# A change to a kernel

A Trainium2 kernel in raw Bass. Each change is traced through the code before it is run; then its result is given, and at the end why.

## The inputs

The reference program's inputs, by name, type and shape:

~~~text
L0_attn_x: float32 [8, 1024, 256]
L0_attn_W_in: float32 [256, 512]
L0_attn_b_in: float32 [512]
L0_attn_conv_w: float32 [256, 1, 4]
L0_attn_conv_b: float32 [256]
L0_attn_W_bc: float32 [256, 32]
L0_attn_b_bc: float32 [32]
L0_attn_W_dt: float32 [256, 256]
L0_attn_b_dt: float32 [256]
L0_attn_A_log: float32 [256, 16]
L0_attn_D: float32 [256]
L0_attn_W_out: float32 [256, 256]
L0_attn_b_out: float32 [256]
L0_attn_ln_g: float32 [256]
L0_attn_ln_b: float32 [256]
L0_ffn_gate_w: float32 [256, 8]
L0_ffn_w1: float32 [8, 256, 512]
L0_ffn_b1: float32 [8, 512]
L0_ffn_ln1_g: float32 [8, 512]
L0_ffn_ln1_b: float32 [8, 512]
L0_ffn_w2: float32 [8, 512, 256]
L0_ffn_b2: float32 [8, 256]
L0_ffn_ln_g: float32 [256]
L0_ffn_ln_b: float32 [256]
~~~

## The kernel

This version passes the check below. Parts that the changes do not touch are left out, as marked.

~~~python
import numpy as np
import concourse.bass as bass
from concourse import mybir
from contextlib import ExitStack, contextmanager
ALU = mybir.AluOpType
ACT = mybir.ActivationFunctionType
AX = mybir.AxisListType
F32 = mybir.dt.float32
BF16 = mybir.dt.bfloat16
I32 = mybir.dt.int32
BATCH, SEQ, DIM, STATE, TAPS = 8, 1024, 256, 16, 4
EXPERTS, HIDDEN = 8, 512
P = 128
EPS = 1e-5
KD = DIM // P
KH = HIDDEN // P
TOKENS = BATCH * SEQ
TILES = TOKENS // P
CHUNK = 512
TPC = CHUNK // P
CHUNKS = TOKENS // CHUNK
PAIRS = STATE // 2
SORTED = 2 * TILES + EXPERTS
LAG = 2
FFN_TURNS = SORTED + LAG
MAMBA_TURNS = CHUNKS * PAIRS
LOADED = FFN_TURNS + 2
GROUP = 8
TURNS = TILES // GROUP
PARTS = 3
BC = 2 * STATE
TASKS = ["ssm0", "ssm1", "gate0", "bc", "dt0", "dt1", "gate1", None]
CONV_TURN = TASKS.index("ssm1") + 1
DT_TAKEN = TASKS.index("dt1") + 1
END_BUFS = 4
CONSTS = 21
class Chain:
    def __init__(self, eng, sem):
        self.eng, self.sem, self.base, self.n = eng, sem, 0, 0
    def mark(self, ins):
        ins.then_inc(self.sem, 1)
        self.n += 1
    def wait(self):
        self.eng.wait_ge(self.sem, self.base + self.n)
    @contextmanager
    def turn(self, i, turns, per_turn):
        base, n = self.base, self.n
        self.base, self.n = base + n + i * per_turn, 0
        yield
        assert self.n == per_turn, (self.n, per_turn)
        self.base, self.n = base, n + turns * per_turn
def build_program(nc, x, W_in, b_in, conv_w, conv_b, W_bc, b_bc, W_dt, b_dt, A_log, D_skip, W_out, b_out,
                  ln_g, ln_b, gate_w, w1, b1, ln1_g, ln1_b, w2, b2, fln_g, fln_b, out):
    x = x.rearrange("b t d -> (b t) d")
    out = out.rearrange("b t d -> (b t) d")
    xnT_d = nc.dram_tensor("xnT_d", [CHUNKS + 2, P, KD * CHUNK], F32).ap()
    sorted_x = nc.dram_tensor("sorted_x", [LOADED * P, DIM], F32).ap()
    sorted_y = nc.dram_tensor("sorted_y", [FFN_TURNS * P, DIM], F32).ap()
    mamba_d = nc.dram_tensor("mamba_d", [TOKENS + CHUNK, DIM], F32).ap()
    b1_parts_d = nc.dram_tensor("b1_parts_d", [PARTS, EXPERTS * HIDDEN], BF16).ap()
    b2_parts_d = nc.dram_tensor("b2_parts_d", [PARTS, EXPERTS * DIM], BF16).ap()
    ctx = ExitStack()
    with ctx:
        def sb(name, shape, dt=F32):
            return ctx.enter_context(nc.sbuf_tensor(name, shape, dt))
        def pb(name, shape):
            return ctx.enter_context(nc.psum_tensor(name, shape, F32))
        def sem(name):
            return ctx.enter_context(nc.semaphore(name))
        w1_sb = sb("w1_sb", [P, EXPERTS, KD, HIDDEN])
        w2_sb = sb("w2_sb", [P, EXPERTS, KH, DIM])
        g1_T = sb("g1_T", [P, EXPERTS * KH])
        be1_T = sb("be1_T", [P, EXPERTS * KH])
        b1_rows = sb("b1_rows", [PARTS, EXPERTS, HIDDEN], BF16)
        b2_rows = sb("b2_rows", [PARTS, EXPERTS, DIM], BF16)
        gate_sb = sb("gate_sb", [P, KD, EXPERTS])
        W_in_sb = sb("W_in_sb", [P, KD, 2 * DIM])
        W_dt_sb = sb("W_dt_sb", [P, KD, DIM])
        W_out_sb = sb("W_out_sb", [P, KD, DIM])
        W_bc_sb = sb("W_bc_sb", [P, KD, PARTS, BC])
        b_in_sb = sb("b_in_sb", [P, 2 * KD])
        conv_w_sb = sb("conv_w_sb", [P, KD, TAPS])
        conv_b_sb = sb("conv_b_sb", [P, KD])
        b_dt_sb = sb("b_dt_sb", [P, KD])
# ... lines 85 to 89 left out
        before = sb("before", [P, P])
# ... lines 91 to 105 left out
            def __init__(self, tensor, size):
                self.tensor, self.size, self.at = tensor, size, 0
            def take(self, *shape):
                n = int(np.prod(shape))
                v = self.tensor[:, self.at:self.at + n]
                self.at += n
                assert self.at <= self.size, (self.at, self.size)
                if len(shape) == 2:
                    return v.rearrange("p (a b) -> p a b", a=shape[0])
                if len(shape) == 3:
                    return v.rearrange("p (a b c) -> p a b c", a=shape[0], b=shape[1])
                return v
# ... lines 118 to 180 left out
        names = """gate_zero w_small w_mamba w_ffn w_end biases_in pads_found pad_fill b_split b_split_out b_rows_in consts_pool zeros_ready
            zero_fill x_in ve_ready sqrt_ready xn_ready tr_ready T_copied logits_done xT_store0 xT_store1
            scores_ready exp_ready chosen_ready counts_ready placed scattered dve_chain A_exp diag_ready
            xT_loaded ssm_ready gate_ready xpad_free xpad_ready gate_raw gate_done conv_ready xc_ready bc_ready
            bc_taken dt_ready bcp_ready soft_taken soft_exp soft_ready dtx_ready seed_done repB_ready repC_ready
            B_copied exp_done dbx_done scan_done hC_done pair_ready sum_done y_gated out_ready mo_copied mo_stored
            xin_loaded xin_T xT_copied h_ready bn_done var_ready ve_h rstd_ready norm_done hT_done gelu_done
            y_ready y_copied y_stored pool_consts
            e_bias e_xb exn_ready e_chain e_var e_sqrt e_scale e_norm""".split()
        names += [f"{n}{q}" for n in ("ex_in", "ey_in", "e_done", "e_store") for q in range(END_BUFS)]
        S = {n: sem(n) for n in names}
        block = ctx.enter_context(nc.Block())
        def column(v, k):
            return v.rearrange("(k p o) -> k p o", p=P, o=1)[k]
        def everywhere(v):
            return v.rearrange("(a n) -> a n", a=1).to_broadcast([P, v.shape[0]])
# ... lines 197 to 215 left out
        W_SMALL, W_MAMBA = 16 * len(small_loads), 16 * len(mamba_loads)
        W_FFN = 16 * (len(w1_loads) + len(w2_loads) + len(rep_loads))
        @block.sync
        def _(sp):
# ... lines 220 to 255 left out
            def load_tile(t):
                sp.wait_ge(S["xin_T"], t)
                sp.dma_start(xin[:, :], sorted_x[bass.ds(t * P, P), :]).then_inc(S["xin_loaded"], 16)
            def store_tile(u):
                sp.wait_ge(S["y_copied"], u + 1)
                sp.dma_start(sorted_y[bass.ds(u * P, P), :], y_out[:, :]).then_inc(S["y_stored"], 16)
            def load_chunk(g):
                sp.dma_start(xT_in, xnT_d[bass.ds(g, 1)].rearrange("o p (k t) -> p (o k) t", k=KD)).then_inc(S["xT_loaded"], 16)
            def store_mamba(c):
                sp.wait_ge(S["mo_copied"], c + 1)
                sp.dma_start(mamba_d[bass.ds(c * CHUNK, CHUNK), :].rearrange("(q p) d -> p q d", p=P),
                             mo_stage[:, :].rearrange("p (q d) -> p q d", d=DIM)).then_inc(S["mo_stored"], 16)
# ... lines 268 to 274 left out
            with sp.Fori(0, BATCH) as b:
                for half in range(2):
                    for pr in range(PAIRS):
                        c = b * 2 + half
                        u = c * PAIRS + pr
                        load_tile(u + 2)
                        store_tile(u)
                        if pr == 2:
                            store_mamba(c)
                        if pr == TASKS.index("gate1"):
                            sp.wait_ge(S["gate_ready"], 2 * c + 4)
                            load_chunk(c + 2)
# ... lines 287 to 297 left out
            def load_pair(k, q):
                t0 = (k * END_BUFS + q) * (2 * P)
                sp.wait_ge(S[f"e_done{q}"], k + 1)
                sp.dma_start(ex[q], x[bass.ds(t0, 2 * P), :].rearrange("(n p) d -> p n d", p=P)).then_inc(S[f"ex_in{q}"], 16)
                sp.dma_start(emo[q], mamba_d[bass.ds(t0 + CHUNK, 2 * P), :].rearrange("(n p) d -> p n d", p=P)).then_inc(S[f"ex_in{q}"], 16)
            def store_pair(k, q):
                t0 = (k * END_BUFS + q) * (2 * P)
                sp.wait_ge(S[f"e_done{q}"], k + 1 + 1)
                sp.dma_start(out[bass.ds(t0, 2 * P), :].rearrange("(n p) d -> p n d", p=P), eo[q]).then_inc(S[f"e_store{q}"], 16)
# ... lines 307 to 317 left out
        def _(pool):
# ... lines 319 to 349 left out
            for i in range(TILES):
                for k in range(2):
                    pool.indirect_dma_start(
                        out=sorted_x, out_offset=bass.IndirectOffsetOnAxis(ap=place[:, i, k:k + 1], axis=0),
                        in_=xn_all[:, i, :], in_offset=None).then_inc(S["scattered"], 16)
            pool.sem_inc(S["dbx_done"], 2)
            pool.memset(gate_silu[1], 0.0).then_inc(S["gate_zero"], 1)
# ... lines 357 to 359 left out
            def inflow_of(s, n, k, g):
                pool.wait_ge(S["B_copied"], s + 1 + 1)
                pool.wait_ge(S["scan_done"], s + 1)
                if n == 0:
                    pool.wait_ge(S["dtx_ready"], g + 1)
                pool.tensor_tensor(inflow[:, k], dtx, B_rep[:, k].rearrange("p (a t) -> p a t", a=1).to_broadcast([P, KD, CHUNK]),
                                   ALU.mult).then_inc(S["dbx_done"], 1)
            def sum_pair(u, before):
                pool.wait_ge(S["hC_done"], 2 * u + 2)
                pool.wait_ge(S["sum_done"], u + 1)
                pool.tensor_tensor(pair_sum[:, :, :], h_sb[:, 2 * before], h_sb[:, 2 * before + 1], ALU.add
                                   ).then_inc(S["pair_ready"], 1)
            def rstd_of(u):
                pool.wait_ge(S["var_ready"], u + 1)
                pool.tensor_tensor(hve[:, :], hmv[:, 1:2], eps_col[:, :], ALU.add).then_inc(S["ve_h"], 1)
                pool.wait_ge(S["ve_h"], u + 1)
                pool.tensor_tensor(hrs[:, :], hve[:, :], half_neg[:, :], ALU.pow).then_inc(S["rstd_ready"], 1)
            for k in range(2):
                inflow_of(k, k, k, 0)
            with pool.Fori(0, BATCH) as b:
                for half in range(2):
                    for pr in range(PAIRS):
                        c = b * 2 + half
                        s = c * STATE + pr * 2
                        sum_pair(c * PAIRS + pr, 1 - pr % 2)
                        inflow_of(s + 2, (pr * 2 + 2) % STATE, 0, c + 1)
                        rstd_of(c * PAIRS + pr)
                        inflow_of(s + 3, (pr * 2 + 3) % STATE, 1, c + 1)
            sum_pair(MAMBA_TURNS, 1)
# ... lines 389 to 398 left out
            for u in range(TILES // 2):
# ... lines 400 to 402 left out
                for t in range(2):
                    for e, dst in enumerate((ey1, ey2)):
                        pool.indirect_dma_start(
                            out=dst[q][:, t, :], out_offset=None, in_=sorted_y,
                            in_offset=bass.IndirectOffsetOnAxis(ap=place_y[:, 2 * u + t, e:e + 1], axis=0)
                        ).then_inc(S[f"ey_in{q}"], 16)
# ... lines 409 to 413 left out
        def _(act):
# ... lines 415 to 420 left out
            with act.Fori(0, TURNS) as j:
# ... lines 422 to 424 left out
                for q in range(GROUP):
                    half, t = q // TPC, q % TPC
                    if t == 0:
                        act.wait_ge(S[f"xT_store{half}"], j * 16 + 16)
                    act.wait_ge(S["tr_ready"], j * GROUP + q + 1 + 1)
                    nc.scalar.activation(stage_T[half][:, :, t, :], psTr[q % 2][:, 0:KD * P].rearrange("p (k t) -> p k t", k=KD),
                                         ACT.Copy).then_inc(S["T_copied"], 1)
                    if t == TPC - 1:
                        act.wait_ge(S["T_copied"], j * GROUP + q + 1)
                        act.dma_start(xnT_d[bass.ds(j * 2 + half, 1)].rearrange("o p n -> p (o n)"),
                                      stage_T[half].rearrange("p k t n -> p (k t n)")).then_inc(S[f"xT_store{half}"], 16)
            act.wait_ge(S["scores_ready"], 1)
            nc.scalar.activation(probs, scratch, ACT.Exp).then_inc(S["exp_ready"], 1)
# ... lines 438 to 441 left out
            act.wait_ge(S["A_exp"], 2)
            act.sem_inc(S["gelu_done"], 1)
            act.wait_ge(S["gate_zero"], 2)
            act.sem_inc(S["gate_done"], 1)
            def copy_B(s, k):
                act.wait_ge(S["repB_ready"], s + 1)
                act.wait_ge(S["dbx_done"], s + 1)
                nc.scalar.activation(B_rep[:, k], psB[:, :], ACT.Copy).then_inc(S["B_copied"], 1)
            def decay_of(s, n, k, g, par):
                if n == 0:
                    act.wait_ge(S["dtx_ready"], g + 1)
                act.wait_ge(S["scan_done"], s + 1)
                for hd in range(KD):
                    e = nc.scalar.activation(decay[:, k, hd], dt_sb[par][:, hd], ACT.Exp, scale=A_sb[:, hd, n:n + 1])
                e.then_inc(S["exp_done"], 1)
            def copy_xT(t):
                act.wait_ge(S["xin_T"], t + 1)
                nc.scalar.activation(ffn_xT[:, :, :], psX[:, 0:KD * P].rearrange("p (k t) -> p k t", k=KD), ACT.Copy
                                     ).then_inc(S["xT_copied"], 1)
            def copy_y(u, src=psX):
                act.wait_ge(S["y_ready"], u + 1)
                act.wait_ge(S["y_stored"], u * 16 + 16)
                nc.scalar.activation(y_out[:, :], src[:, 0:DIM], ACT.Copy).then_inc(S["y_copied"], 1)
            def expert(u):
                return act.value_load(expert_of[0:1, bass.ds(u - 1 + LAG, 1)], min_val=0, max_val=EXPERTS - 1)
            def gelu(u, e):
                act.wait_ge(S["y_ready"], u + 1)
                act.wait_ge(S["hT_done"], u + 1)
                for k in range(KH):
                    a = nc.scalar.activation(h_T[:, k, :], psT[:, k * P:(k + 1) * P], ACT.Gelu,
                                             scale=g1_T[:, bass.ds(e * KH + k, 1)], bias=be1_T[:, bass.ds(e * KH + k, 1)])
                a.then_inc(S["gelu_done"], 1)
            def take_dt(hd, g, par):
                act.wait_ge(S["dt_ready"], 2 * g + hd + 1)
                nc.scalar.activation(mid[:, hd], psX[:, :], ACT.Abs, bias=b_dt_sb[:, hd:hd + 1])
                nc.scalar.activation(dt_sb[par][:, hd], psX[:, :], ACT.Relu, bias=b_dt_sb[:, hd:hd + 1]
                                     ).then_inc(S["soft_taken"], 1)
            def conv_silu(g):
                act.wait_ge(S["conv_ready"], g + 1)
                nc.scalar.activation(x_conv, mid, ACT.Silu).then_inc(S["xc_ready"], 1)
            def gate_silu_of(g, par):
                act.wait_ge(S["gate_raw"], 2 * g + 2)
                nc.scalar.activation(gate_silu[par], gate_silu[par], ACT.Silu).then_inc(S["gate_done"], 1)
            def soft_exp(g):
                act.wait_ge(S["soft_taken"], 2 * g + 2)
                nc.scalar.activation(mid, mid, ACT.Exp, scale=-1.0).then_inc(S["soft_exp"], 1)
            def soft_ln(g):
                act.wait_ge(S["soft_exp"], g + 1)
                nc.scalar.activation(mid, mid, ACT.Ln, bias=1.0).then_inc(S["soft_ready"], 1)
            conv_silu(0)
            gate_silu_of(0, 0)
            take_dt(0, 0, 0)
            take_dt(1, 0, 0)
            soft_exp(0)
            soft_ln(0)
            for k in range(2):
                copy_B(k, k)
                decay_of(k, k, k, 0, 0)
            copy_xT(0)
            with act.Fori(0, BATCH) as b:
                for half in range(2):
                    for pr in range(PAIRS):
                        c = b * 2 + half
                        u = c * PAIRS + pr
                        s = c * STATE + pr * 2
                        g, ahead = c + 1, 1 - half
                        state = [(pr * 2 + 2 + k) % STATE for k in range(2)]
                        par = half if pr < PAIRS - 1 else ahead
                        e = expert(u)
                        if TASKS[pr - 1] in ("dt0", "dt1"):
                            take_dt(int(TASKS[pr - 1][-1]), g, ahead)
                        copy_B(s + 2, 0)
                        decay_of(s + 2, state[0], 0, g, par)
                        copy_y(u)
                        copy_B(s + 3, 1)
                        copy_xT(u + 1)
                        if pr == DT_TAKEN:
                            soft_exp(g)
                            soft_ln(g)
                        gelu(u, e)
                        if pr == CONV_TURN:
                            act.wait_ge(S["seed_done"], g + 1)
                            conv_silu(g)
                        if pr == PAIRS - 1:
                            gate_silu_of(g, ahead)
                        decay_of(s + 3, state[1], 1, g, par)
            with act.Fori(MAMBA_TURNS, FFN_TURNS) as u:
                copy_xT(u + 1)
                copy_y(u, psC)
                gelu(u, expert(u))
            def normalise_x(k, off):
                q, n = off % END_BUFS, k + off // END_BUFS
                act.wait_ge(S[f"ex_in{q}"], 32 * (n + 1))
                for t in range(2):
                    at = bass.ds((k * END_BUFS + off) * 2 + t, 1)
                    a = nc.scalar.activation(exn[q][:, t, :], ex[q][:, t, :], ACT.Identity, scale=rstd[:, at], bias=shift[:, at])
                a.then_inc(S["exn_ready"], 1)
            def root(k, off):
                q = off % END_BUFS
                act.wait_ge(S["e_var"], k * END_BUFS + off + 1)
                nc.scalar.activation(ers[q], emv[q][:, :, :, 1], ACT.Sqrt, bias=eps_col[:, 0:1]).then_inc(S["e_sqrt"], 1)
            def normalise_sums(k, off):
                q = off % END_BUFS
                act.wait_ge(S["e_scale"], k * END_BUFS + off + 1)
                for t in range(2):
                    for l, v in enumerate((er0, er1)):
                        a = nc.scalar.activation(v[q][:, t, :], v[q][:, t, :], ACT.Identity,
                                                 scale=ers[q][:, t, l:l + 1], bias=enm[q][:, t, l:l + 1])
                a.then_inc(S["e_norm"], 1)
            PAIRS_E = TILES // 2
            normalise_x(0, 0)
            normalise_x(0, 1)
            root(0, 0)
            with act.Fori(0, (PAIRS_E - END_BUFS) // END_BUFS) as k:
                for q in range(END_BUFS):
                    normalise_x(k, q + 2)
                    root(k, q + 1)
                    normalise_sums(k, q)
            for p in range(PAIRS_E - END_BUFS, PAIRS_E):
                if p + 2 < PAIRS_E:
                    normalise_x(0, p + 2)
                if p + 1 < PAIRS_E:
                    root(0, p + 1)
                normalise_sums(0, p)
        @block.tensor
        def _(pe):
            for name, ahead in (("tr_ready", 1), ("sum_done", 1)):
                pe.sem_inc(S[name], ahead)
            pe.wait_ge(S["pool_consts"], CONSTS)
            pe.wait_ge(S["w_small"], W_SMALL)
            def logits_of(j, q):
                t = j * GROUP + q
                pe.wait_ge(S["T_copied"], t + 1)
                for k in range(KD):
                    m = nc.tensor.matmul(psX[:, bass.ds(t * EXPERTS, EXPERTS)], stage_T[q // TPC][:, k, q % TPC, :],
                                         gate_sb[:, k, :], start=(k == 0), stop=(k == KD - 1))
                m.then_inc(S["logits_done"], 1)
# ... lines 579 to 599 left out
            def transpose_x(t):
                pe.wait_ge(S["xin_loaded"], 16 * (t + 1))
                for k in range(KD):
                    m = nc.tensor.transpose(psX[:, k * P:(k + 1) * P], xin[:, k * P:(k + 1) * P], ident[:, :])
                m.then_inc(S["xin_T"], 1)
            def transpose_h(u):
                pe.wait_ge(S["norm_done"], u + 1)
                pe.wait_ge(S["gelu_done"], u + 1)
                for k in range(KH):
                    m = nc.tensor.transpose(psT[:, k * P:(k + 1) * P], h_norm[:, k * P:(k + 1) * P], ident[:, :])
                m.then_inc(S["hT_done"], 1)
            def expert(t):
                return pe.value_load(expert_of[0:1, bass.ds(t + LAG, 1)], min_val=0, max_val=EXPERTS - 1)
            def up(t, e):
                pe.wait_ge(S["xT_copied"], t + 1)
                pe.wait_ge(S["norm_done"], t + 1)
                for k in range(KD):
                    nc.tensor.matmul(psH[:, :], ffn_xT[:, k, :], w1_sb[:, bass.ds(e, 1), k, :].rearrange("p o h -> p (o h)"),
                                     start=(k == 0), stop=False)
                nc.tensor.matmul(psH[:, :], ones_bf[:, :], b1_rows[:, bass.ds(e, 1), :].rearrange("p o h -> p (o h)"),
                                 start=False, stop=True).then_inc(S["h_ready"], 1)
            def down(u, e, taken=None, g=None, dst=psX):
                if taken is not None:
                    wait_taken(taken, g)
                pe.wait_ge(S["xT_copied"], u + 1)
                pe.wait_ge(S["gelu_done"], u + 1)
                for k in range(KH):
                    nc.tensor.matmul(dst[:, 0:DIM], h_T[:, k, :], w2_sb[:, bass.ds(e, 1), k, :].rearrange("p o d -> p (o d)"),
                                     start=(k == 0), stop=False)
                nc.tensor.matmul(dst[:, 0:DIM], ones_bf[:, :], b2_rows[:, bass.ds(e, 1), :].rearrange("p o d -> p (o d)"),
                                 start=False, stop=True).then_inc(S["y_ready"], 1)
            def spread_B(s, n, par, g):
                if n == 0:
                    pe.wait_ge(S["bcp_ready"], g + 1)
                pe.wait_ge(S["B_copied"], s + 1)
                nc.tensor.matmul(psB[:, :], pick[:, n, :], bc_parts[par], start=True, stop=True).then_inc(S["repB_ready"], 1)
            def spread_C(s, n, k, par):
                pe.wait_ge(S["hC_done"], s + 1)
                nc.tensor.matmul(psC[:, k * CHUNK:(k + 1) * CHUNK], pick[:, n + STATE, :], bc_parts[par],
                                 start=True, stop=True).then_inc(S["repC_ready"], 1)
            def add_up(u):
                pe.wait_ge(S["pair_ready"], u + 1 + 1)
                for hd in range(KD):
                    m = nc.tensor.matmul(psY[:, hd * CHUNK:(hd + 1) * CHUNK], ident[:, :], pair_sum[:, hd],
                                         start=False, stop=True, skip_group_check=True)
                m.then_inc(S["sum_done"], 1)
            def seed():
                for hd in range(KD):
                    m = nc.tensor.matmul(psY[:, hd * CHUNK:(hd + 1) * CHUNK], diagD[:, hd, :], x_conv[:, hd], start=True, stop=True)
                m.then_inc(S["seed_done"], 1)
            def project(dst, weights, src, done):
                for k in range(KD):
                    m = nc.tensor.matmul(dst, weights[k], src[:, k], start=(k == 0), stop=(k == KD - 1))
                m.then_inc(S[done], 1)
            def task(name, g):
                hd = int(name[-1]) if name[-1].isdigit() else 0
                if name[:3] == "ssm":
                    pe.wait_ge(S["xT_loaded"], 16 * (g + 1))
                    project(psX[:, :], [W_in_sb[:, k, hd * P:(hd + 1) * P] for k in range(KD)], xT_in, "ssm_ready")
                elif name[:4] == "gate":
                    project(psX[:, :], [W_in_sb[:, k, DIM + hd * P:DIM + (hd + 1) * P] for k in range(KD)], xT_in, "gate_ready")
                elif name == "bc":
                    pe.wait_ge(S["xc_ready"], g + 1)
                    project(psX[0:PARTS * BC, :], [W_bc_sb[:, k, :, :].rearrange("p r n -> p (r n)") for k in range(KD)],
                            x_conv, "bc_ready")
                elif name[:2] == "dt":
                    project(psX[:, :], [W_dt_sb[:, k, hd * P:(hd + 1) * P] for k in range(KD)], x_conv, "dt_ready")
            def wait_taken(name, g):
                sem_of, count = {"ssm0": ("xpad_ready", 2 * g + 1), "ssm1": ("xpad_ready", 2 * g + 2),
                                 "gate0": ("gate_raw", 2 * g + 1), "gate1": ("gate_raw", 2 * g + 2),
                                 "bc": ("bc_taken", g + 1),
                                 "dt0": ("soft_taken", 2 * g + 1), "dt1": ("soft_taken", 2 * g + 2)}[name]
                pe.wait_ge(S[sem_of], count)
            def project_out(c):
                pe.wait_ge(S["y_gated"], c + 1)
                for q in range(TPC):
                    for k in range(KD):
                        m = nc.tensor.matmul(psY[:, q * DIM:(q + 1) * DIM], gated[:, k, q * P:(q + 1) * P], W_out_sb[:, k, :],
                                             start=(k == 0), stop=(k == KD - 1))
                m.then_inc(S["out_ready"], 1)
            order = ["ssm0", "ssm1", "gate0", "gate1", "bc", "dt0", "dt1"]
            for at, name in enumerate(order):
                if at:
                    wait_taken(order[at - 1], 0)
                task(name, 0)
            wait_taken("dt1", 0)
            seed()
            spread_B(0, 0, 0, 0)
            spread_C(0, 0, 0, 0)
            spread_B(1, 1, 0, 0)
            transpose_x(0)
            up(0, expert(0))
            with pe.Fori(0, BATCH) as b:
                for half in range(2):
                    for pr in range(PAIRS):
                        c = b * 2 + half
                        u = c * PAIRS + pr
                        s = c * STATE + pr * 2
                        g, ahead = c + 1, 1 - half
                        state = [(pr * 2 + 2 + k) % STATE for k in range(2)]
                        par = half if pr < PAIRS - 1 else ahead
                        e_down, e_up = expert(u - LAG), expert(u + 1)
                        spread_B(s + 2, state[0], par, g)
                        down(u, e_down, TASKS[pr - 1] if pr > 0 else None, g)
                        transpose_h(u)
                        spread_B(s + 3, state[1], par, g)
                        spread_C(s + 1, pr * 2 + 1, 1, half)
                        pe.wait_ge(S["y_copied"], u + 1)
                        transpose_x(u + 1)
                        if pr == 1:
                            pe.wait_ge(S["mo_copied"], c + 1)
                            seed()
                        add_up(u)
                        spread_C(s + 2, state[0], 0, par)
                        pe.wait_ge(S["xT_copied"], u + 1 + 1)
                        if TASKS[pr] is not None:
                            task(TASKS[pr], g)
                        up(u + 1, e_up)
                        if pr == 0:
                            project_out(c)
            add_up(MAMBA_TURNS)
            project_out(CHUNKS)
            with pe.Fori(MAMBA_TURNS, FFN_TURNS) as u:
                e_down, e_up = expert(u - LAG), expert(u + 1)
                transpose_x(u + 1)
                transpose_h(u)
                pe.wait_ge(S["y_copied"], u)
                down(u, e_down, dst=psC)
                up(u + 1, e_up)
        @block.vector
        def _(dve):
            V = nc.vector
            chain = Chain(dve, S["dve_chain"])
            one = lambda v, shape: v.to_broadcast(shape)
            def hold():
                V.memset(held[:, :], 0.0)
            for name, ahead in (("norm_done", 1), ("scan_done", 2), ("hC_done", 2),
                                *((f"e_done{q}", 1) for q in range(END_BUFS))):
                dve.sem_inc(S[name], ahead)
            dve.wait_ge(S["biases_in"], 32)
            for r in range(PARTS):
                V.tensor_copy(bsplit_bf[:, r, :], bsplit[:, :]).then_inc(S["b_split"], 1)
                dve.wait_ge(S["b_split"], 2 * r + 1)
                if r < PARTS - 1:
                    V.tensor_tensor(bsplit[:, :], bsplit[:, :], bsplit_bf[:, r, :], ALU.subtract).then_inc(S["b_split"], 1)
                    dve.wait_ge(S["b_split"], 2 * r + 2)
            with dve.Fori(0, TURNS) as j:
                with chain.turn(j, TURNS, 2 * GROUP + 1):
                    dve.wait_ge(S["x_in"], 16 * (j + 1) + 16)
                    for q in range(GROUP):
                        chain.mark(V.bn_stats(stats[:, q, :], xn_all[:, bass.ds(j * GROUP + q, 1), :].rearrange("p o d -> p (o d)")))
                    chain.wait()
                    hold()
                    for q in range(GROUP):
                        chain.mark(V.bn_aggr(turn_mv[:, q, :], stats[:, q, :]))
                    chain.wait()
                    V.tensor_copy(mean_var[:, bass.ds(j * GROUP, GROUP), :], turn_mv[:, :, :]).then_inc(S["ve_ready"], 1)
                    dve.wait_ge(S["sqrt_ready"], j + 1)
                    r8 = rstd[:, bass.ds(j * GROUP, GROUP)]
                    chain.mark(V.reciprocal(r8, r8))
                    chain.wait()
                    for q in range(GROUP):
                        t = bass.ds(j * GROUP + q, 1)
                        v = xn_all[:, t, :].rearrange("p o d -> p (o d)")
                        if q == 0:
                            dve.wait_ge(S["tr_ready"], j * GROUP + 1)
                        V.tensor_scalar(xn_turn[:, q, :], v, mean_var[:, t, 0], rstd[:, t], ALU.subtract, ALU.mult
                                        ).then_inc(S["xn_ready"], 1)
                    for q in range(GROUP):
# ... lines 769 to 771 left out
            def step(ins):
                chain.mark(ins)
                chain.wait()
# ... lines 775 to 787 left out
            def choose(top, best):
                step(V.tensor_reduce(best[:, :], probs, AX.X, ALU.max))
                step(V.tensor_tensor(scratch, probs, per_tile(best), ALU.is_ge))
                step(V.tensor_scalar(scratch, scratch, -float(EXPERTS), None, ALU.mult))
                step(V.tensor_tensor(scratch, scratch, per_expert(iota_e), ALU.add))
                step(V.tensor_reduce(t3[:, :], scratch, AX.X, ALU.min))
                step(V.tensor_tensor(top, scratch, per_tile(t3), ALU.is_equal))
            choose(top1, t1)
            step(V.tensor_scalar(scratch, top1, -2.0, None, ALU.mult))
            step(V.tensor_tensor(probs, probs, scratch, ALU.add))
            choose(top2, t2)
# ... lines 799 to 817 left out
            step(V.tensor_tensor(rows_start[:, :], tiles_end[:, :], tiles_of[:, :], ALU.subtract))
            step(V.tensor_scalar(rows_start[:, :], rows_start[:, :], float(P), None, ALU.mult))
            step(V.tensor_tensor(upto, upto, count, ALU.subtract))
            step(V.tensor_tensor(upto, upto, rows_start[:, :].rearrange("p (e o) -> p e o", o=1).to_broadcast([P, EXPERTS, TILES]), ALU.add))
# ... lines 822 to 826 left out
            step(V.tensor_copy(place[:, :, :], place_f[:, :, :]))
            step(V.tensor_scalar(place_f[:, :, :], place_f[:, :, :], float(LAG * P), None, ALU.add))
            step(V.tensor_copy(place_y[:, :, :], place_f[:, :, :]))
            shape = [1, LOADED, EXPERTS]
            step(V.tensor_tensor(slot_cmp[0:1], slots[0:1, :].rearrange("p (t o) -> p t o", o=1).to_broadcast(shape),
                                 tiles_end[0:1, :].rearrange("p (o e) -> p o e", o=1).to_broadcast(shape), ALU.is_ge))
            step(V.tensor_reduce(slots[0:1, :], slot_cmp[0:1], AX.X, ALU.add))
            step(V.tensor_scalar(slots[0:1, :], slots[0:1, :], float(EXPERTS - 1), None, ALU.min))
            V.tensor_copy(expert_of[:, LAG:], slots[0:1, :]).then_inc(S["placed"], 1)
            dve.wait_ge(S["w_small"], W_SMALL)
            for hd in range(KD):
                V.tensor_scalar(diagD[:, hd, :], ident[:, :], D_sb[:, hd:hd + 1], None, ALU.mult).then_inc(S["diag_ready"], 1)
            dve.wait_ge(S["scattered"], 16 * 2 * TILES)
            prep = Chain(dve, chain.sem)
            prep.base, prep.n = chain.base, chain.n
            def scan_of(u, n, k, half):
                s = 2 * u + k
                buf = 2 * (n // 2 % 2) + k
                if k == 0:
                    dve.wait_ge(S["pair_ready"], u + 1)
                dve.wait_ge(S["exp_done"], s + 1)
                dve.wait_ge(S["dbx_done"], s + 2 + 1)
                for hd in range(KD):
                    start = 0.0 if half == 0 else h_last[:, hd, n:n + 1]
                    a = V.tensor_tensor_scan(h_sb[:, buf, hd], decay[:, k, hd], inflow[:, k, hd], start, ALU.mult, ALU.add)
                a.then_inc(S["scan_done"], 1)
            def keep_last(u, n):
                buf = 2 * (n // 2 % 2)
                dve.wait_ge(S["scan_done"], 2 * u + 2 + 2)
                prep.mark(V.tensor_copy(h_last[:, :, n:n + 2].rearrange("p h n -> p n h"), h_sb[:, buf:buf + 2, :, CHUNK - 1]))
            def times_C(u, n, k, half):
                s = 2 * u + k
                h = h_sb[:, 2 * (n // 2 % 2) + k]
                dve.wait_ge(S["scan_done"], s + 2 + 1)
                if half == 0 and k == 0:
                    prep.wait()
                dve.wait_ge(S["repC_ready"], s + 1)
                V.tensor_tensor(h, h, psC[:, k * CHUNK:(k + 1) * CHUNK].rearrange("p (a t) -> p a t", a=1)
                                .to_broadcast([P, KD, CHUNK]), ALU.mult).then_inc(S["hC_done"], 1)
            def hidden_stats(u):
                dve.wait_ge(S["h_ready"], u + 1)
                V.bn_stats(hstats[:, :], psH[:, :]).then_inc(S["bn_done"], 1)
                dve.wait_ge(S["bn_done"], u + 1)
            def hidden_aggregate():
                V.bn_aggr(hmv[:, :], hstats[:, :]).then_inc(S["var_ready"], 1)
            def hidden_norm(u):
                dve.wait_ge(S["rstd_ready"], u + 1)
                dve.wait_ge(S["hT_done"], u + 1)
                V.tensor_scalar(h_norm[:, :], psH[:, :], hmv[:, 0:1], hrs[:, 0:1], ALU.subtract, ALU.mult
                                ).then_inc(S["norm_done"], 1)
            def pad_left(zero):
                if zero:
                    V.memset(xpad[:, :, 0:TAPS - 1], 0.0).then_inc(S["xpad_free"], 1)
                else:
                    V.tensor_copy(xpad[:, :, 0:TAPS - 1], xpad[:, :, CHUNK:]).then_inc(S["xpad_free"], 1)
            def take(name, g, par):
                if name in ("ssm0", "ssm1"):
                    hd = int(name[-1])
                    dve.wait_ge(S["ssm_ready"], 2 * g + hd + 1)
                    dve.wait_ge(S["xpad_free"], g + 1)
                    V.tensor_scalar(xpad[:, hd, TAPS - 1:], psX[:, :], b_in_sb[:, hd:hd + 1], None, ALU.add
                                    ).then_inc(S["xpad_ready"], 1)
                elif name in ("gate0", "gate1"):
                    hd = int(name[-1])
                    dve.wait_ge(S["gate_ready"], 2 * g + hd + 1)
                    V.tensor_scalar(gate_silu[par][:, hd], psX[:, :], b_in_sb[:, KD + hd:KD + hd + 1], None, ALU.add
                                    ).then_inc(S["gate_raw"], 1)
                elif name == "bc":
                    dve.wait_ge(S["bc_ready"], g + 1)
                    V.tensor_scalar(bc_f, psX[0:PARTS * BC, :], b_bc_sb[:, 0:1], None, ALU.add).then_inc(S["bc_taken"], 1)
            def copy_mo(c):
                dve.wait_ge(S["out_ready"], c + 1)
                dve.wait_ge(S["mo_stored"], c * 16 + 16)
                V.tensor_tensor(mo_stage[:, :].rearrange("p (q d) -> p q d", q=TPC), psY[:, :].rearrange("p (q d) -> p q d", q=TPC),
                                b_out_rep[:, :].rearrange("p (q d) -> p q d", q=1).to_broadcast([P, TPC, DIM]), ALU.add
                                ).then_inc(S["mo_copied"], 1)
            def convolve(g, hd):
                dve.wait_ge(S["xpad_ready"], 2 * g + hd + 1)
                for t in range(TAPS):
                    src, w = xpad[:, hd, t:t + CHUNK], conv_w_sb[:, hd, t:t + 1]
                    if t == 0:
                        a = V.tensor_scalar(mid[:, hd], src, w, conv_b_sb[:, hd:hd + 1], ALU.mult, ALU.add)
                    else:
                        prep.wait()
                        a = V.scalar_tensor_tensor(mid[:, hd], src, w, mid[:, hd], ALU.mult, ALU.add)
                    if t == TAPS - 1 and hd == KD - 1:
                        a.then_inc(S["conv_ready"], 1)
                    else:
                        prep.mark(a)
            def split_bc(g, par):
                parts = bc_parts[par]
                dve.wait_ge(S["bc_taken"], g + 1)
                prep.mark(V.tensor_copy(parts, bc_f))
                prep.wait()
                prep.mark(V.tensor_tensor(bc_f, bc_f, parts, ALU.subtract))
                prep.wait()
                prep.mark(V.tensor_copy(bc_mid, bc_f))
                prep.wait()
                prep.mark(V.tensor_copy(parts[BC:2 * BC, :], bc_mid[BC:2 * BC, :]))
                V.tensor_tensor(parts[2 * BC:, :], bc_f[2 * BC:, :], bc_mid[2 * BC:, :], ALU.subtract).then_inc(S["bcp_ready"], 1)
            def finish_dt(g, par):
                dve.wait_ge(S["soft_ready"], g + 1)
                prep.mark(V.tensor_tensor(dt_sb[par], dt_sb[par], mid, ALU.add))
                prep.wait()
                dve.wait_ge(S["dbx_done"], g * STATE + 2)
                V.tensor_tensor(dtx, dt_sb[par], x_conv, ALU.mult).then_inc(S["dtx_ready"], 1)
            def gate(c, par):
                dve.wait_ge(S["sum_done"], c * PAIRS + 2)
                dve.wait_ge(S["gate_done"], c + 1)
                V.tensor_tensor(gated, psY[:, :].rearrange("p (a t) -> p a t", a=KD), gate_silu[par], ALU.mult
                                ).then_inc(S["y_gated"], 1)
            pad_left(True)
            for name in ("ssm0", "ssm1", "gate0", "gate1"):
                take(name, 0, 0)
            for hd in range(KD):
                convolve(0, hd)
            take("bc", 0, 0)
            split_bc(0, 0)
            finish_dt(0, 0)
            dve.wait_ge(S["seed_done"], 1)
            PER_CHUNK = KD * TAPS - 1 + 4 + 1
            with dve.Fori(0, BATCH) as b:
                with prep.turn(b, BATCH, 2 * PER_CHUNK + PAIRS):
                    for half in range(2):
                        for pr in range(PAIRS):
                            c = b * 2 + half
                            u = c * PAIRS + pr
                            g, ahead = c + 1, 1 - half
                            if pr > 0 and TASKS[pr - 1] is not None:
                                take(TASKS[pr - 1], g, ahead)
                            scan_of(u, pr * 2, 0, half)
                            scan_of(u, pr * 2 + 1, 1, half)
                            if half == 0:
                                keep_last(u, pr * 2)
                            if pr == 1:
                                copy_mo(c)
                            hidden_stats(u)
                            times_C(u, pr * 2, 0, half)
                            hidden_aggregate()
                            if pr == 0:
                                pad_left(ahead == 0)
                            if pr in (CONV_TURN - 1, CONV_TURN):
                                convolve(g, pr - CONV_TURN + 1)
                            times_C(u, pr * 2 + 1, 1, half)
                            if pr == 0:
                                gate(c, ahead)
                            hidden_norm(u)
                            if pr == TASKS.index("bc") + 1:
                                split_bc(g, ahead)
                            if pr == DT_TAKEN:
                                finish_dt(g, ahead)
            gate(CHUNKS, 1)
            copy_mo(CHUNKS)
            with dve.Fori(MAMBA_TURNS, FFN_TURNS) as u:
                hidden_stats(u)
                hold()
                hidden_aggregate()
                hidden_norm(u)
            dve.wait_ge(S["w_end"], 16 * len(end_loads))
            e_chain = Chain(dve, S["e_chain"])
            two = lambda v: v.rearrange("p (o d) -> p o d", o=1).to_broadcast([P, 2, DIM])
            def sums(k, off):
                q, n = off % END_BUFS, k + off // END_BUFS
                tile = (k * END_BUFS + off) * 2
                dve.wait_ge(S["exn_ready"], k * END_BUFS + off + 1)
                e_chain.mark(V.tensor_tensor(er0[q], emo[q], exn[q], ALU.add))
                dve.wait_ge(S[f"ey_in{q}"], 64 * (n + 1))
                for y, k2, base in ((ey1, 0, exn), (ey2, 1, er1)):
                    for t in range(2):
                        e_chain.mark(V.scalar_tensor_tensor(er1[q][:, t, :], y[q][:, t, :], weight[:, bass.ds(tile + t, 1), k2],
                                                            base[q][:, t, :], ALU.mult, ALU.add))
                    e_chain.wait()
                for l, v in enumerate((er0, er1)):
                    for t in range(2):
                        e_chain.mark(V.bn_stats(estats[q][:, t, l, :], v[q][:, t, :]))
                e_chain.wait()
                hold()
                for t in range(2):
                    for l in range(2):
                        a = V.bn_aggr(emv[q][:, t, l, :], estats[q][:, t, l, :])
                a.then_inc(S["e_var"], 1)
            def scales(k, off):
                q = off % END_BUFS
                dve.wait_ge(S["e_sqrt"], k * END_BUFS + off + 1)
                e_chain.mark(V.reciprocal(ers[q], ers[q]))
                e_chain.wait()
                V.scalar_tensor_tensor(enm[q], emv[q][:, :, :, 0], -1.0, ers[q], ALU.mult, ALU.mult).then_inc(S["e_scale"], 1)
            def result(k, off):
                q = off % END_BUFS
                p = k * END_BUFS + off
                dve.wait_ge(S["e_norm"], p + 1)
                for v, gain in ((er0, e_g0), (er1, e_g1)):
                    e_chain.mark(V.tensor_tensor(v[q], v[q], two(gain), ALU.mult))
                e_chain.wait()
                e_chain.mark(V.tensor_tensor(er0[q], er0[q], er1[q], ALU.add))
                dve.wait_ge(S["e_xb"], p + 1)
                e_chain.wait()
                V.tensor_tensor(eo[q], eo[q], er0[q], ALU.add).then_inc(S[f"e_done{q}"], 1)
            PAIRS_E = TILES // 2
            PER_PAIR = 1 + 4 + 4 + 1 + 3
# ... lines 1027 to 1041 left out
_INS = ['L0_attn_x', 'L0_attn_W_in', 'L0_attn_b_in', 'L0_attn_conv_w', 'L0_attn_conv_b', 'L0_attn_W_bc', 'L0_attn_b_bc',
# ... lines 1043 to 1045 left out
def kernel(**inputs):
# ... lines 1047 to 1052 left out
    for name in _INS:
        a = _np.ascontiguousarray(inputs[name])
        arrays[name] = a
        args.append(nc.dram_tensor(name, a.shape, _mybir.dt.from_np(a.dtype), kind="ExternalInput").ap())
    args.append(nc.dram_tensor("out", (BATCH, SEQ, DIM), F32, kind="ExternalOutput").ap())
# ... lines 1058 to 1061 left out
~~~

## The check

Each version is built for the chip and then run in the instruction-level simulator with its race detector on. The run must end, and the outputs must be finite and agree with the reference within bounds. A version can fail by a data race, a semaphore race, a deadlock, NaN or inf, wrong values, a read of memory that it has not written, or a refusal by the build. The simulator fills memory that was never written with NaN and refuses most reads of bytes that still belong to an earlier tile.

## Change 1, to the kernel above

~~~diff
--- before.py
+++ after.py
@@ -29,8 +29,9 @@
 TURNS = TILES // GROUP
 PARTS = 3
 BC = 2 * STATE
-TASKS = ["ssm0", "ssm1", "gate0", "bc", "dt0", "dt1", "gate1", None]
+TASKS = ["ssm0", "ssm1", "gate0", "dt0", "dt1", "bc", "gate1", None]
 CONV_TURN = TASKS.index("ssm1") + 1
+GATE_TURN = 6
 DT_TAKEN = TASKS.index("dt1") + 1
 END_BUFS = 4
 CONSTS = 21
@@ -489,7 +490,6 @@
                 act.wait_ge(S["soft_exp"], g + 1)
                 nc.scalar.activation(mid, mid, ACT.Ln, bias=1.0).then_inc(S["soft_ready"], 1)
             conv_silu(0)
-            gate_silu_of(0, 0)
             take_dt(0, 0, 0)
             take_dt(1, 0, 0)
             soft_exp(0)
@@ -522,8 +522,8 @@
                         if pr == CONV_TURN:
                             act.wait_ge(S["seed_done"], g + 1)
                             conv_silu(g)
-                        if pr == PAIRS - 1:
-                            gate_silu_of(g, ahead)
+                        if pr == GATE_TURN:
+                            gate_silu_of(c, half)
                         decay_of(s + 3, state[1], 1, g, par)
             with act.Fori(MAMBA_TURNS, FFN_TURNS) as u:
                 copy_xT(u + 1)
@@ -659,10 +659,10 @@
                 elif name[:4] == "gate":
                     project(psX[:, :], [W_in_sb[:, k, DIM + hd * P:DIM + (hd + 1) * P] for k in range(KD)], xT_in, "gate_ready")
                 elif name == "bc":
-                    pe.wait_ge(S["xc_ready"], g + 1)
                     project(psX[0:PARTS * BC, :], [W_bc_sb[:, k, :, :].rearrange("p r n -> p (r n)") for k in range(KD)],
                             x_conv, "bc_ready")
                 elif name[:2] == "dt":
+                    pe.wait_ge(S["xc_ready"], g + 1)
                     project(psX[:, :], [W_dt_sb[:, k, hd * P:(hd + 1) * P] for k in range(KD)], x_conv, "dt_ready")
             def wait_taken(name, g):
                 sem_of, count = {"ssm0": ("xpad_ready", 2 * g + 1), "ssm1": ("xpad_ready", 2 * g + 2),
@@ -677,12 +677,12 @@
                         m = nc.tensor.matmul(psY[:, q * DIM:(q + 1) * DIM], gated[:, k, q * P:(q + 1) * P], W_out_sb[:, k, :],
                                              start=(k == 0), stop=(k == KD - 1))
                 m.then_inc(S["out_ready"], 1)
-            order = ["ssm0", "ssm1", "gate0", "gate1", "bc", "dt0", "dt1"]
+            order = ["ssm0", "ssm1", "gate0", "gate1", "dt0", "dt1", "bc"]
             for at, name in enumerate(order):
                 if at:
                     wait_taken(order[at - 1], 0)
                 task(name, 0)
-            wait_taken("dt1", 0)
+            wait_taken("bc", 0)
             seed()
             spread_B(0, 0, 0, 0)
             spread_C(0, 0, 0, 0)
@@ -706,15 +706,17 @@
                         spread_C(s + 1, pr * 2 + 1, 1, half)
                         pe.wait_ge(S["y_copied"], u + 1)
                         transpose_x(u + 1)
-                        if pr == 1:
-                            pe.wait_ge(S["mo_copied"], c + 1)
-                            seed()
-                        add_up(u)
+                        if pr != 1:
+                            add_up(u)
                         spread_C(s + 2, state[0], 0, par)
                         pe.wait_ge(S["xT_copied"], u + 1 + 1)
                         if TASKS[pr] is not None:
                             task(TASKS[pr], g)
                         up(u + 1, e_up)
+                        if pr == 1:
+                            pe.wait_ge(S["mo_copied"], c + 1)
+                            seed()
+                            add_up(u)
                         if pr == 0:
                             project_out(c)
             add_up(MAMBA_TURNS)
@@ -940,9 +942,9 @@
                 take(name, 0, 0)
             for hd in range(KD):
                 convolve(0, hd)
+            finish_dt(0, 0)
             take("bc", 0, 0)
             split_bc(0, 0)
-            finish_dt(0, 0)
             dve.wait_ge(S["seed_done"], 1)
             PER_CHUNK = KD * TAPS - 1 + 4 + 1
             with dve.Fori(0, BATCH) as b:
@@ -958,11 +960,11 @@
                             scan_of(u, pr * 2 + 1, 1, half)
                             if half == 0:
                                 keep_last(u, pr * 2)
-                            if pr == 1:
-                                copy_mo(c)
                             hidden_stats(u)
                             times_C(u, pr * 2, 0, half)
                             hidden_aggregate()
+                            if pr == 1:
+                                copy_mo(c)
                             if pr == 0:
                                 pad_left(ahead == 0)
                             if pr in (CONV_TURN - 1, CONV_TURN):
@@ -973,7 +975,7 @@
                             hidden_norm(u)
                             if pr == TASKS.index("bc") + 1:
                                 split_bc(g, ahead)
-                            if pr == DT_TAKEN:
+                            if pr == PAIRS - 2:
                                 finish_dt(g, ahead)
             gate(CHUNKS, 1)
             copy_mo(CHUNKS)
~~~

### Trace

1. The hunks in order.
- `TASKS` becomes ssm0, ssm1, gate0, dt0, dt1, bc, gate1, None. `CONV_TURN` stays 2, `DT_TAKEN` moves from 6 to 5, bc is taken in turn 6, and `GATE_TURN = 6` is new.
- ACT: the prologue `gate_silu_of(0, 0)` goes. In the loop, `gate_silu_of(g, ahead)` at pr 7 becomes `gate_silu_of(c, half)` at pr 6 (`gate_silu`, `gate_raw`, `gate_done`).
- PE: the `xc_ready` wait moves from bc to dt. The prologue order and its last `wait_taken` change. At pr 1, `seed` and `add_up` move behind `task` and `up` (`psY`, `mo_copied`, `seed_done`, `sum_done`).
- DVE: the prologue runs `finish_dt` before bc. `copy_mo` moves behind `hidden_aggregate`. `finish_dt` sits at `PAIRS - 2` = 6.

2. Prologue, `mid` and the conv. ACT runs `conv_silu(0)` (`xc_ready` 1), then `take_dt(0)`, which needs `dt_ready` 1. PE's dt0 waits for `xc_ready` 1, so the Abs into `mid` follows the Silu that reads `mid`. Before dt0, `wait_taken("gate1", 0)` needs `gate_raw` 2, and DVE takes gate1 before convolving. dt1 needs `soft_taken` 1, and bc needs `soft_taken` 2 before it overwrites `psX`. DVE's `finish_dt(0, 0)` waits `soft_ready` 1 from ACT, which needs only dt0 and dt1. Then `take("bc")` waits `bc_ready` 1, and PE finally waits `bc_taken` 1. No cycle here. bc comes after dt0 on the in-order PE, which already waited `xc_ready`, so dropping bc's own wait is covered.

3. `finish_dt` waits `dbx_done >= g * STATE + 2`. For g = 0 that is 2, supplied by `pool.sem_inc(S["dbx_done"], 2)`, after Pool's scatters. DVE already waited for `scattered`. Pool then does `memset(gate_silu[1])`; part of the surrounding Pool code is left out. ACT's `copy_B(0)` wants `repB_ready` 1, from PE after `seed`; nothing PE needs waits on ACT's copy first. This closes.

4. Counts of `gate_done`. ACT increments it once by `sem_inc` after `gate_zero` 2. Formerly the prologue gave 2 and pr 7 of chunk c gave c + 3. DVE's `gate(c, par)` waits `gate_done >= c + 1`, at pr 0 of chunk c, with `par = ahead`, that is 1 - half. So `gate(c)` handles the output of chunk c - 1, whose gate buffer is parity of c - 1 = `ahead`. `gate(0, 1)` uses the zeroed `gate_silu[1]` with count 1: still met. `gate(1, 0)` needs 2: now given by `gate_silu_of(0, 0)` at chunk 0 pr 6. `gate(16, 1)` needs 17: given by chunk 15, half 1. The total is 1 + 16 = 17, so every count matches exactly.

5. Does `gate_silu_of(c, half)` see complete data? It waits `gate_raw >= 2c + 2`. Chunk 0's raw gates come from the prologue: 2. Chunk c's raw gates, g = c, were taken in chunk c - 1: gate0 at pr 3, gate1 at pr 7, both with par = `ahead` = parity of c. At chunk c pr 6 the count wanted is met by gate1 of chunk c - 1, and gate0 of g = c + 1, taken at chunk c pr 3, may push it to 2c + 3; that is a later increment by the same engine in order, so 2c + 2 still means both earlier ones. No ambiguity.

6. Overwrite of the gate buffers. `take("gate0", g, ahead)` at chunk c pr 3 writes `gate_silu[ahead]`, last read by `gate(c, ahead)` at pr 0 on DVE itself. Is a DVE write after a DVE read ordered? The same pair existed at the same distance, and waits stand between: `project_out(c)` on PE needs `y_gated` c + 1, `copy_mo(c)` on DVE waits `out_ready` c + 1. So the read was complete. ACT's in-place Silu on that buffer occurred in chunk c - 1 pr 6 and `gate(c)` waited for `gate_done` c + 1. The Silu at pr 6 of chunk c works on `gate_silu[half]`, while DVE writes `gate_silu[ahead]` at pr 3 and 7: different buffers. For chunk 0, the raw write at pr 3 is into `gate_silu[1]`, zeroed by Pool, ordered by `gate_done` 1 through `gate_zero`.

7. PSUM `psX` in the loop. `down(u, ..., TASKS[pr - 1], g)` waits the taking of the previous task. At pr 4: dt0's `soft_taken` 2g + 1, from ACT's `take_dt` at pr 4, at the start of ACT's turn. At pr 5: dt1. At pr 6: `bc_taken` g + 1, from DVE `take` at turn start. At pr 7: gate1. The ACT order at pr 4 is expert, `take_dt`, `copy_B`: `take_dt` needs `dt_ready` 2g + 1, which PE's pr 3 gives. No cycle.

8. dt0 at pr 3 waits `xc_ready` g + 1 on PE. ACT's `conv_silu(g)` runs at pr 2 after `gelu(u)`, waiting `seed_done` g + 1 and `conv_ready` g + 1. DVE's second `convolve` is at pr 2 in front of `times_C(u, pr * 2 + 1)`. The former bc sat at pr 3 too, so the timing is unchanged. `x_conv` for g is then read by dt0, dt1, bc at pr 3, 4, 5, and by DVE at pr 6 in `finish_dt`. The seed of chunk c + 1 reads it at pr 1. Does `conv_silu(g + 1)`, in the next chunk at pr 2, come after all? `seed_done` g + 2 comes from the PE after bc, and `finish_dt` at pr 6 precedes the DVE's `conv_ready`. Closed.

9. `mid` in the loop. `convolve(g)` writes halves at pr 1 and pr 2; previous readers are ACT's `soft_ln` and DVE's `finish_dt` at pr 6 of the chunk before, which waits `soft_ready`. `take_dt` Abs writes `mid` after `conv_silu` read it on ACT, with PE's `xc_ready` wait and `dt_ready` between. At pr 5 ACT now does `take_dt(1)` and, after `copy_xT`, `soft_exp(g)` and `soft_ln(g)` with waits `soft_taken` 2g + 2 and `soft_exp` g + 1. Right order.

10. `finish_dt` at pr 6 keeps its former turn number. It waits `dbx_done >= g * STATE + 2`. For c = 0, g = 1: 18, meaning 16 real inflows done, s = 0..15. Pool at pr 6 issues s + 2 = 14 and s + 3 = 15, and inflow 16 waits `dtx_ready` 2. Inflow 15 at pr 6 comes after `rstd_of(u)`, which needs `var_ready` u + 1 from `hidden_aggregate` at pr 6, and waits `scan_done` 16, that is 2 initial + 14 scans, so all of u = 6's scans are done already. `B_copied` 17 needs ACT's pr 6 second copy, plus `psB` from PE. All these are issued in front of `finish_dt`'s dependence? ACT's pr 6: `copy_B(14)`, `decay_of`, `copy_y`, `copy_B(15)`: `copy_y` needs `y_ready` 7 from PE `down` at pr 6, needing `bc_taken` from DVE at the start of pr 6. Fine. ACT's order after it: gelu, then `gate_silu_of(c, half)`, whose `gate_raw` has long been met.

11. `dt_sb[ahead]` readers. At chunk c, `decay_of` for n in 2..15 uses `dt_sb[half]`, and `take_dt` writes the other, at pr 4 and 5, last read by decays of chunk c - 1 on ACT, including its pr 6. Earlier by one turn but still long after. `split_bc` runs at pr 6 for bc, just before `finish_dt`.

12. `bc_parts[ahead]` is now written at pr 6 instead of pr 4. PE first reads it at pr 6? In PE, at pr 6, `par` = half; `spread_B(s + 2, state[0], par, g)` with n = 14; `spread_C(s + 2, 14, 0, half)`. At pr 7: `par = ahead`, `state[0]` = 0, `spread_B` waits `bcp_ready` g + 1. `spread_C(s + 1, 15, 1, half)` reads half; fine. DVE's `split_bc` at pr 6 needs nothing of PE's pr 7. Its earlier readers: `bc_parts[ahead]` was last read by `spread_C(s + 1, 15, 1, ...)` in chunk c - 1 at pr 7, and `times_C` awaited `repC_ready`. `bc_f` is written by take at pr 6 and by the split in that turn, after the last split's waits. The wait `prep.wait()` inside the split: the last `bc_f` reader ends with `bcp_ready`, a chunk ago. PSUM `psX[0:96]` read by DVE at pr 6, PE `down` waits `bc_taken`.

13. The `prep` counts. Per chunk: convolve 7, split 4, finish 1 = 12 = `PER_CHUNK`; `keep_last` 8 in half 0. The prologue order affects only the sequence: `finish_dt` 1, split 4, same total. `prep.wait()` in `times_C` waits for everything marked so far, all issued earlier on DVE. Fine.

14. The `psY` move at pr 1, PE. New order: `transpose_x`, `spread_C(s + 2)`, wait `xT_copied`, `task("ssm1")`, `up(u + 1)`, wait `mo_copied` c + 1, `seed`, `add_up(u)`. DVE at pr 1: take ssm0, scans, keep, `hidden_stats`, `times_C(u, 2, 0)`, `hidden_aggregate`, `copy_mo(c)`, `convolve(g, 0)`, `times_C(u, 3, 1)`, `hidden_norm`. PE's `up(u + 1)` waits `norm_done >= t + 1` with t = u + 1, so u + 2; with the initial 1 that means `hidden_norm(u)` done, at the end of DVE's pr 1. That includes `times_C(u, 3, 1)`, whose `repC_ready` s + 2 comes from `spread_C(s + 1, 3, 1)`, earlier in PE's turn. `hidden_norm(u)` also waits `rstd_ready` and `hT_done` u + 1; the name's initial offset is in an unseen line if any, and `transpose_h(u)` precedes in PE anyway. So `up` does not hang on `seed`.

15. Does anything DVE needs at pr 1 depend on `seed` or `add_up(1)`? `copy_mo(1st)` waits `out_ready` c + 1 from `project_out(c)` at pr 0, and `mo_stored`. `scan_of(u)` at pr 1 waits `pair_ready` u + 1; `pair_ready` u + 1 is Pool's `sum_pair(u - 1)`, or `sum_pair(u)` with no initial offset: `sum_pair(0)` gives 1. The single offset needed is resolved by `add_up`, which waits `pair_ready` u + 2, so one increment is given ahead on a left-out line. Then `scan_of(1)` needs only `sum_pair(0)`, and no DVE wait at pr 1 names `seed_done` or `sum_done`. Pool's `sum_pair(2)` waits `sum_done` 3, that is 1 ahead plus `add_up(0)` and `add_up(1)`; Pool's pr 1 `rstd_of(1)`, which `up` needs, stands in front of it. No cycle.

16. Correctness of `psY`. `copy_mo(c)` reads it, `mo_copied` c + 1 gates `seed`, whose `start=True` overwrites both halves, then `add_up(1)` adds turn 0's pair. No other matmul writes `psY` between. `add_up(0)` at pr 0 still completes the old chunk, and `gate(c)` waits `sum_done` 8c + 2, which is exactly 1 + (8c + 1). The sum is unaltered.

17. `seed_done` c + 2 now comes at the end of PE's pr 1, and ACT's `conv_silu(g)` asks for it at pr 2, behind `gelu(u)`. PE reaches it without ACT's pr 2. `x_conv` is still chunk c's when seed reads it, as that Silu waits for seed.

18. The tail. The last ACT silu of chunk 16 is gone; its raw data has no reader, since `gate(CHUNKS, 1)` reads `gate_silu[1]`, chunk 15, done at pr 6. SP's `load_chunk` keys on index 6 for gate1, unchanged, and waits `gate_ready` 2c + 4. Buffer placement is on left-out lines (partly left out: kernel), but no access that matters to the tail moves past its old last turn, 7.

19. Weighing. No fault was met. The riskiest new accesses are `seed` behind `up`, closed by `pe.wait_ge(S["mo_copied"], c + 1)` together with Pool's `rstd_of` preceding the next `sum_pair`, and the late in-place Silu, closed by `dve.wait_ge(S["gate_done"], c + 1)`. The forecast is that the version passes.

Verdict before the run: it passes the check (chance of passing: 88 in 100).

### Result

The version passed the check.

## Why change 1 passed

A near version deadlocked:

~~~text
DeadlockException: Deadlock detected!
simulate(): machine quiescent with 12 timeline(s) still parked — deadlock:
  Core 0: DVE waits for PL, PL waits for DVE.
  The program has branches, so an instruction said to be still to come may never run.
  Core 0: DVE is stuck at I-6747 (TensorTensor, kernel.py:934): dbx_done (Sem154) is 16 and must be >= 18. PL I-1180 (TensorTensor, kernel.py:366) adds 1 on each pass of its loop, and PL is stuck in that loop at I-1318; 31 more instructions would add to it.
[cut]
~~~

From that version to this one:

~~~diff
--- before.py
+++ after.py
@@ -976,5 +976,5 @@
                             if pr == TASKS.index("bc") + 1:
                                 split_bc(g, ahead)
-                            if pr == DT_TAKEN:
+                            if pr == PAIRS - 2:
                                 finish_dt(g, ahead)
             gate(CHUNKS, 1)
~~~

The tightest place is `finish_dt`, whose `dve.wait_ge(S["dbx_done"], g * STATE + 2)` makes DVE wait for all sixteen inflows of the current chunk before overwriting `dtx`. For c = 0, g = 1, that is 18: 2 from `pool.sem_inc(S["dbx_done"], 2)` plus inflows 0 to 15. Pool issues inflows 14 and 15 in its turn 6, and `inflow_of(15)` waits for `scan_done` 16, which is 2 ahead plus the scans of states 0 to 13. DVE issues scans 12 and 13 at the start of turn 6. So the wait may stand in turn 6, behind those scans, but not in turn 5.

The new `TASKS` moves `DT_TAKEN` from 6 to 5. `if pr == PAIRS - 2:` keeps `finish_dt` in turn 6, and `hidden_aggregate()`, which Pool's `rstd_of` needs between the two inflows, precedes it too.

The near version kept `if pr == DT_TAKEN:`. Through turn 5 Pool can issue inflows 0 to 13, so `dbx_done` is 2 + 14 = 16, as the message prints, against 18. Pool's next step is likely `inflow_of(14)`, needing `scan_done` 15 while it stands at 2 + 12 = 14: the next scan lies behind the stuck DVE. The message confirms that DVE and PL wait for each other. The rule comes from the code's counts.

The trace in hindsight. The forecast was right. Step 10 decided it: it counted 18, placed inflows 14 and 15 in Pool's turn 6, and tied `scan_done` 16 to scans that DVE has already issued in that turn. It did not say what turn 5 would do; the near version's message supplies that.



Step 15 inferred one `pair_ready` increment given ahead from a left-out line, and steps 3, 14 and 18 also touch lines left out. The simulator pass settles for this run the open doubts on buffer placement, the moved `seed` and the late in-place Silu. A run on the chip: not run.

To carry over. When a task reorder moves a turn index that also places a consumer, recount that consumer's semaphore target at its new turn, and check that the increments it waits for need nothing its own engine issues later.
